# A change to a kernel

A Trainium2 kernel in raw Bass. Each change is traced through the code before it is run; then its result is given, and at the end why.

## The inputs

From the reference program:

~~~python
kernel_name = 'mk_xattn_seq_d1_seqx_r4_a8b0ba'
_drawn_inputs = setup_inputs
def setup_inputs(seed: int=0):
    np.random.seed(seed)
    _w = jnp.asarray
    def _rec_inputs():
        import jax
        import jax.numpy as jnp
        _rk = jax.random.key(seed)
        x = -0.0003929 + 0.9999 * jax.random.normal(jax.random.fold_in(_rk, 1), (1, 2048, 256), jnp.float32)
        _lenS = 2048 - jax.random.randint(jax.random.fold_in(_rk, 7), (1,), 0, max(1, 2048 // 4) + 1, jnp.int32)
        _lenS2 = 1601 - jax.random.randint(jax.random.fold_in(_rk, 8), (1,), 0, max(1, 1601 // 4) + 1, jnp.int32)
        _ctx_1024P = jax.random.normal(jax.random.fold_in(_rk, 11), (1, 16, 256), jnp.float32)
        _ctx_1024c = jax.random.dirichlet(jax.random.fold_in(_rk, 511), 0.3 * jnp.ones((16,), jnp.float32), (1, 1601))
        _ctx_1024t = jnp.einsum('bsk,bkd->bsd', _ctx_1024c, _ctx_1024P)
        _ctx_1024t = _ctx_1024t * jax.lax.rsqrt(jnp.mean(jnp.square(_ctx_1024t)) + 1e-12) * 0.953939
        ctx_1024 = 0.000227908 + 0.99994 * (_ctx_1024t + 0.3 * jax.random.normal(jax.random.fold_in(_rk, 611), (1, 1601, 256), jnp.float32))
        itok_BxS_0_255 = jax.random.randint(jax.random.fold_in(_rk, 12), (1, 2048), 0, 64, jnp.int32)
        return (x, ctx_1024, itok_BxS_0_255)
    x, ctx_1024, itok_BxS_0_255 = _rec_inputs()
    def _L0_xattn_setup():
        import jax, jax.numpy as jnp
        import numpy as np
        import math
        EPS_RMS = 1.1920929e-07
        EPS_DEN = 1e-06
        def rmsnorm(x, gamma):
            ms = jnp.mean(x * x, axis=-1, keepdims=True)
            return x * jax.lax.rsqrt(ms + EPS_RMS) * gamma
        key = jax.random.key(seed)
        ks = jax.random.split(key, 8)
        B, T, K, D = (4, 1024, 64, 256)
        x_tokens = jax.random.normal(ks[0], (B, T, D), dtype=jnp.float32)
        ctx = jax.random.normal(ks[1], (B, K, D), dtype=jnp.float32)
        idx = jnp.sort(jax.random.randint(ks[2], (B, T), 0, K), axis=-1)
        s = 1.0 / math.sqrt(D)
        Wq = jax.random.normal(ks[3], (D, D), dtype=jnp.float32) * s
        Wk = jax.random.normal(ks[4], (D, D), dtype=jnp.float32) * s
        Wv = jax.random.normal(ks[5], (D, D), dtype=jnp.float32) * s
        Wo = jax.random.normal(ks[6], (D, D), dtype=jnp.float32) * s
        return {'x_tokens': x_tokens, 'ctx': ctx, 'ctx_index_per_token': idx, 'gamma_q': jnp.ones((D,), jnp.float32), 'gamma_kv': jnp.ones((D,), jnp.float32), 'Wq': Wq, 'Wk': Wk, 'Wv': Wv, 'Wo': Wo}
    _L0_xattn_all = _L0_xattn_setup()
    _L0_xattn_in = {k: v for k, v in _L0_xattn_all.items() if k in ('gamma_q', 'gamma_kv', 'Wq', 'Wk', 'Wv', 'Wo')}
    del _L0_xattn_all
    return {'x': x, 'ctx_1024': ctx_1024, 'itok_BxS_0_255': itok_BxS_0_255, 'L0_xattn_gamma_q': _L0_xattn_in['gamma_q'], 'L0_xattn_gamma_kv': _L0_xattn_in['gamma_kv'], 'L0_xattn_Wq': _L0_xattn_in['Wq'], 'L0_xattn_Wk': _L0_xattn_in['Wk'], 'L0_xattn_Wv': _L0_xattn_in['Wv'], 'L0_xattn_Wo': _L0_xattn_in['Wo']}
def setup_inputs(seed=0):
    import zlib
    import numpy as np
    out = dict(_drawn_inputs(seed))
    spreads = {'L0_xattn_gamma_q': (1.0, 0.2), 'L0_xattn_gamma_kv': (1.0, 0.2)}
    factors = {}
    for name, (base, spread) in spreads.items():
        noise = np.random.default_rng([zlib.crc32(name.encode()), seed]).standard_normal(out[name].shape)
        drawn = base * np.exp(spread * noise) if base else spread * noise
        out[name] = jnp.asarray(drawn.astype(out[name].dtype))
    for name, factor in factors.items():
        out[name] = (out[name] * factor).astype(out[name].dtype)
    return out
~~~

## The kernel

This version passes the check below. Parts that the changes do not touch are left out, as marked.

~~~python
from contextlib import ExitStack
import numpy as np
import concourse.bass as bass
from concourse import mybir
F32 = mybir.dt.float32
F32R = mybir.dt.float32r
I32 = mybir.dt.int32
ALU = mybir.AluOpType
ACT = mybir.ActivationFunctionType
AX_X = mybir.AxisListType.X
P = 128
EPS_RMS = 1.1920929e-07
EPS_DEN = 1e-06
HEADS = 16
NEIGHBOURS = 3
KEYS = 1601
HALF = P // 2
BLOCKS = -(-(KEYS + 1) // HALF)
ALIAS = BLOCKS * HALF - 1
ROWS = BLOCKS * HALF + 2
def local_attention(nc, x, x_t, ctx, ctx_t, index_row, index_cols, gamma_q, gamma_kv, wq_t, wkv_t, wo_t, y):
    T, D = x.shape
    HD = D // HEADS
    C = D // P
    PAIR = 2 * P
    PAIRS = T // PAIR
    LAST = PAIRS - 1
    ND = NEIGHBOURS * D
    G = 2 * ND
    NH = 2 * NEIGHBOURS * HEADS
    BOUND = EPS_DEN * HD
    SQUARE_SCALE = (BOUND / D) ** 0.5
    with ExitStack() as stack:
        def sb(name, shape, dt=F32):
            return stack.enter_context(nc.sbuf_tensor(name, shape, dt))
        def sem(name):
            return stack.enter_context(nc.semaphore(name))
# ... lines 38 to 41 left out
        gkv = sb("gkv", [P, C])
# ... lines 43 to 52 left out
        cx = sb("cx", [P, NEIGHBOURS, D])
        cx_sq = sb("cx_sq", [P, D])
# ... lines 55 to 66 left out
        xt = sb("xt", [P, 2, C, PAIR])
        x_sq = sb("x_sq", [P, D])
        bound = sb("bound", [P, T // P])
        onehot = sb("onehot", [P, T], F32R)
        q = sb("q", [P, 2, 2, D])
        prod = sb("prod", [P, G])
        score = sb("score", [P, NH])
        weight = sb("weight", [P, NH])
        total = sb("total", [P, 2 * HEADS])
        total_b = sb("total_b", [P, 2 * HEADS])
        inverse = sb("inverse", [P, 2 * HEADS])
        weight_n = sb("weight_n", [P, NH])
        wv = sb("wv", [P, 2, G])
        part = sb("part", [P, 2, D])
        o = sb("o", [P, 2, 2, D])
        o_t = sb("o_t", [P, 2, C, PAIR])
        y_sb = sb("y_sb", [P, 2, 2, D])
        far_key = sb("far_key", [P, 1])
# ... lines 85 to 88 left out
        far_k = sb("far_k", [P, PAIRS, G])
        far_v = sb("far_v", [P, PAIRS, G])
        ps_k = stack.enter_context(nc.psum_tensor("ps_k", [P, G], F32))
        ps_v = stack.enter_context(nc.psum_tensor("ps_v", [P, G], F32))
        ps_qy = stack.enter_context(nc.psum_tensor("ps_qy", [P, 2, D], F32))
        ps_t = stack.enter_context(nc.psum_tensor("ps_t", [P, C, PAIR], F32))
        in_index_part = sem("in_index_part")
        in_cx = sem("in_cx")
        in_cx_t = sem("in_cx_t")
        in_index = sem("in_index")
        in_index_rest = sem("in_index_rest")
# ... lines 100 to 130 left out
        q_copied = sem("q_copied")
        bound_ready = sem("bound_ready")
        k_picked = sem("k_picked")
        v_picked = sem("v_picked")
        multiplied = sem("multiplied")
        scored = sem("scored")
        weighed = sem("weighed")
        totalled = sem("totalled")
        bounded = sem("bounded")
        inverted = sem("inverted")
        normalised = sem("normalised")
        v_weighed = sem("v_weighed")
        half_summed = sem("half_summed")
# ... lines 144 to 147 left out
        y_copied = sem("y_copied")
# ... lines 149 to 162 left out
        far_rows_squared = sem("far_rows_squared")
# ... lines 164 to 176 left out
        far_k_joined = sem("far_k_joined")
        far_v_joined = sem("far_v_joined")
        near_steps = dict(tg=cx_tg_ready, squared=rows_squared, mean=mean_ready, root=root_ready,
                          root_inv=root_inv_ready, ratio=ratio_ready, root_2=root_2_ready, rescale=rescale_ready,
                          projected=projected, scaled=scaled_ready, rounded=rounded, table=table_ready)
        far_steps = dict(tg=far_cx_tg_ready, squared=far_rows_squared, mean=far_mean_ready, root=far_root_ready,
                         root_inv=far_root_inv_ready, ratio=far_ratio_ready, root_2=far_root_2_ready,
                         rescale=far_rescale_ready, projected=far_projected, scaled=far_scaled, rounded=far_rounded,
                         table=far_table_ready)
# ... lines 186 to 192 left out
        TABLE_STEPS = 2 * NEIGHBOURS
        FAR_LOADS = 3 * 16
        def reach(eng, semaphore, value):
            if not isinstance(value, int) or value > 0:
                eng.wait_ge(semaphore, value)
        BANK = 512
        last_t = ps_k[:, 0:D].rearrange("p (c t) -> p c t", c=C)
        last_y = [ps_k[:, BANK:BANK + D], ps_k[:, 2 * BANK:2 * BANK + D]]
        @block.sync
        def _(sp):
            sp.dma_start(index_part[:], index_cols).then_inc(in_index_part, 16)
            sp.dma_start(cx[0:HALF], ctx3[0:HALF]).then_inc(in_cx, 16)
            sp.dma_start(cx[HALF:P], ctx3[0:HALF]).then_inc(in_cx, 16)
            sp.dma_start(wkv[:, :, 0:D], wkv_t_tiles[:, :, 0:D]).then_inc(in_k, 16)
            sp.dma_start(wq[:], wq_t.rearrange("(c p) n -> p c n", p=P)).then_inc(in_q, 16)
            def load(p):
                if p >= 2:
                    sp.wait_ge(in_x[p % 2], 32 * (p // 2))
                    sp.wait_ge(q_ready, p - 1)
                sp.dma_start(xt[:, p % 2], x_t_tiles[:, :, p * PAIR:(p + 1) * PAIR]).then_inc(in_x[p % 2], 16)
                sp.dma_start(xs[:, 2 * p:2 * p + 2], x_tiles[:, 2 * p:2 * p + 2]).then_inc(in_x[p % 2], 16)
            def store(p):
                sp.wait_ge(finished, p + 1)
                sp.dma_start(y_tiles[:, 2 * p:2 * p + 2], xs[:, 2 * p:2 * p + 2]).then_inc(stored, 16)
            load(0)
            sp.dma_start(wkv[:, :, D:2 * D], wkv_t_tiles[:, :, D:2 * D]).then_inc(in_v, 16)
            load(1)
            sp.dma_start(index_all[:, PAIR:T], index_row[:, PAIR:T].broadcast_to([P, T - PAIR])).then_inc(in_index_rest, 16)
            sp.dma_start(wo[:], wo_t.rearrange("(c p) n -> p c n", p=P)).then_inc(in_o, 16)
            sp.wait_ge(beyond_ready, 1)
            is_beyond = sp.value_load(beyond[0:1, 0:1], min_val=0, max_val=1)
            with sp.If(is_beyond > 0):
                sp.wait_ge(in_cx, 32)
                sp.wait_ge(in_cx_t, 32)
                with sp.Fori(1, BLOCKS) as b:
                    sp.wait_ge(far_table_ready, (b - 1) * TABLE_STEPS + 1)
                    sp.dma_start(cx_t[:], ctx_t_tiles[:, :, bass.ds(b * HALF, HALF + 2)]).then_inc(far_in, 16)
                    sp.dma_start(cx[0:HALF], ctx3[bass.ds(b * HALF, HALF)]).then_inc(far_in, 16)
                    sp.dma_start(cx[HALF:P], ctx3[bass.ds(b * HALF, HALF)]).then_inc(far_in, 16)
                sp.wait_ge(far_table_ready, (BLOCKS - 1) * TABLE_STEPS + 1)
                sp.dma_start(cx_t[:], ctx_t_tiles[:, :, 0:HALF + 2]).then_inc(far_in, 16)
                sp.dma_start(cx[0:HALF], ctx3[0:HALF]).then_inc(far_in, 16)
                sp.dma_start(cx[HALF:P], ctx3[0:HALF]).then_inc(far_in, 16)
            for p in range(PAIRS):
                if p + 2 <= LAST:
                    load(p + 2)
                if p >= 1:
                    store(p - 1)
            for a in range(2):
                sp.wait_ge(last_finished, a + 1)
                n = 2 * LAST + a
                sp.dma_start(y_tiles[:, n], xs[:, n]).then_inc(stored, 16)
            sp.wait_ge(stored, 16 * (PAIRS + 1))
        @block.scalar
        def _(act):
            act.dma_start(cx_t[:], ctx_t_tiles[:, :, 0:HALF + 2]).then_inc(in_cx_t, 16)
            act.dma_start(gkv[:], gamma_kv).then_inc(in_cx_t, 16)
            act.dma_start(gq[:], gamma_q).then_inc(in_q, 16)
            act.dma_start(index_all[:, 0:PAIR], index_row[:, 0:PAIR].broadcast_to([P, PAIR])).then_inc(in_index, 16)
            def row_roots(arrived, count, steps, n):
                act.wait_ge(arrived, count)
                for j in range(NEIGHBOURS):
                    reach(act, steps["squared"], n * NEIGHBOURS + j)
                    nc.scalar.activation(cx_sq[:], cx[:, j], ACT.Square,
                                         accum_out=sums[:, j:j + 1]).then_inc(steps["squared"], 1)
                act.wait_ge(steps["mean"], n + 1)
                nc.scalar.activation(root[:], mean[:], ACT.Sqrt).then_inc(steps["root"], 1)
            def round_table(kv, steps, n):
                for j in range(NEIGHBOURS):
                    act.wait_ge(steps["scaled"], n * TABLE_STEPS + kv * NEIGHBOURS + j + 1)
                    nc.scalar.activation(table[:, kv, j * D:(j + 1) * D], scaled[:, kv, j * D:(j + 1) * D],
                                         ACT.Copy).then_inc(steps["rounded"], 1)
            act.wait_ge(beyond_ready, 1)
            is_beyond = act.value_load(beyond[0:1, 0:1], min_val=0, max_val=1)
            with act.If(is_beyond > 0):
                act.wait_ge(in_cx, 32)
                nc.scalar.activation(cx_sq[:, 0:1], cx[:, 0, 0:1], ACT.Square).then_inc(far_rows_squared, 1)
                with act.Fori(1, BLOCKS) as b:
                    row_roots(far_in, b * FAR_LOADS, far_steps, b - 1)
                    round_table(0, far_steps, b - 1)
                    round_table(1, far_steps, b - 1)
                act.wait_ge(far_in, BLOCKS * FAR_LOADS)
                act.wait_ge(far_rows_squared, 1 + (BLOCKS - 1) * NEIGHBOURS)
            row_roots(in_cx, 32, near_steps, 0)
            def squares(p):
                act.wait_ge(in_x[p % 2], 32 * (p // 2 + 1))
                for n in (2 * p, 2 * p + 1):
                    reach(act, bound_ready, n)
                    nc.scalar.activation(x_sq[:], xs[:, n], ACT.Square, scale=SQUARE_SCALE,
                                         accum_out=bound[:, n:n + 1]).then_inc(bound_ready, 1)
            def copy_q(p):
                act.wait_ge(q_ready, p + 1)
                reach(act, multiplied, p - 1)
                nc.scalar.activation(q[:, p % 2], ps_qy[:], ACT.Copy).then_inc(q_copied, 1)
            def copy_turned(p):
                act.wait_ge(turned, p + 1)
                reach(act, y_ready, p - 1)
                nc.scalar.activation(o_t[:, p % 2], ps_t[:], ACT.Copy).then_inc(turned_copied, 1)
            def copy_y(p):
                act.wait_ge(y_ready, p + 1)
                reach(act, finished, p - 1)
                nc.scalar.activation(y_sb[:, p % 2], ps_qy[:], ACT.Copy).then_inc(y_copied, 1)
            round_table(0, near_steps, 0)
            copy_q(0)
            squares(0)
            round_table(1, near_steps, 0)
            copy_q(1)
            squares(1)
            for p in range(PAIRS + 1):
                if p >= 2:
                    copy_y(p - 2)
                if 1 <= p <= LAST:
                    copy_turned(p - 1)
                if p + 2 <= LAST:
                    copy_q(p + 2)
                    squares(p + 2)
            act.wait_ge(last_turned, 1)
            nc.scalar.activation(o_t[:, LAST % 2, :, 0:P], ps_t[:, :, 0:P], ACT.Copy).then_inc(last_turned_copied[0], 1)
        @block.vector
        def _(dve):
            def scale_context(arrived, count, steps):
                dve.wait_ge(arrived, count)
                for c in range(C):
                    first = cx_t[:, c, 0:HALF]
                    around = bass.AP(tensor=first.tensor, offset=first.offset,
                                     ap=[first.ap[0], [1, NEIGHBOURS], [0, 2], [1, HALF]])
                    nc.vector.tensor_scalar(cx_tg[:, c], around, gkv[:, c:c + 1], None,
                                            ALU.mult).then_inc(steps["tg"], 1)
            def invert_norm(steps, n):
                dve.wait_ge(steps["squared"], (n + 1) * NEIGHBOURS + (steps is far_steps))
                nc.vector.tensor_scalar(mean[:], sums[:], 1.0 / D, EPS_RMS, ALU.mult, ALU.add).then_inc(steps["mean"], 1)
                dve.wait_ge(steps["root"], n + 1)
                nc.vector.reciprocal(root_inv[:], root[:]).then_inc(steps["root_inv"], 1)
                dve.wait_ge(steps["root_inv"], n + 1)
                nc.vector.tensor_tensor(ratio[:], mean[:], root_inv[:], ALU.mult).then_inc(steps["ratio"], 1)
                dve.wait_ge(steps["ratio"], n + 1)
                nc.vector.tensor_tensor(root_2[:], root[:], ratio[:], ALU.add).then_inc(steps["root_2"], 1)
                dve.wait_ge(steps["root_2"], n + 1)
                nc.vector.reciprocal(rescale[:], root_2[:]).then_inc(steps["rescale"], 1)
                dve.wait_ge(steps["rescale"], n + 1)
            def fill_table(kv, steps, n):
                ps = (ps_k, ps_v)[kv]
                first = n * TABLE_STEPS + kv * NEIGHBOURS
                for j in range(NEIGHBOURS):
                    dve.wait_ge(steps["projected"], n * 4 + kv * 2 + j // 2 + 1)
                    nc.vector.tensor_scalar(scaled[:, kv, j * D:(j + 1) * D], ps[:, j * D:(j + 1) * D],
                                            rescale[:, j:j + 1], 2.0, ALU.mult, ALU.mult).then_inc(steps["scaled"], 1)
                for j in range(NEIGHBOURS):
                    at = slice(j * D, (j + 1) * D)
                    dve.wait_ge(steps["rounded"], first + j + 1)
                    nc.vector.tensor_tensor(table[HALF:P, kv, at], scaled[HALF:P, kv, at],
                                            table[HALF:P, kv, at].bitcast(F32), ALU.subtract).then_inc(steps["table"], 1)
# ... lines 345 to 359 left out
            def find(first, end):
                nc.vector.tensor_scalar(onehot[:, first:end], index_all[:, first:end], key[:, 0:1], None,
                                        ALU.is_equal).then_inc(onehot_ready, 1)
            dve.wait_ge(beyond_ready, 1)
            is_beyond = dve.value_load(beyond[0:1, 0:1], min_val=0, max_val=1)
            with dve.If(is_beyond > 0):
# ... lines 366 to 374 left out
                with dve.Fori(1, BLOCKS) as b:
                    scale_context(far_in, b * FAR_LOADS, far_steps)
                    nc.vector.tensor_scalar(far_key[:], far_key[:], float(HALF), None, ALU.add).then_inc(far_key_ready, 1)
                    dve.wait_ge(far_key_ready, b + 1)
                    invert_norm(far_steps, b - 1)
                    fill_table(0, far_steps, b - 1)
                    fill_table(1, far_steps, b - 1)
                    with dve.Fori(0, PAIRS) as p:
                        pair_index = index_all[:, bass.ds(p * PAIR, PAIR)]
                        nc.vector.tensor_scalar(far_alias[:], pair_index, -1.0, ALIAS + 1.0, ALU.is_equal,
                                                ALU.mult).then_inc(far_alias_ready, 1)
                        dve.wait_ge(far_alias_ready, (b - 1) * PAIRS + p + 1)
                        nc.vector.scalar_tensor_tensor(out=far_index[:], in0=pair_index, scalar=KEYS + 1.0,
                                                       in1=far_alias[:], op0=ALU.min, op1=ALU.add).then_inc(far_index_ready, 1)
                        dve.wait_ge(far_index_ready, (b - 1) * PAIRS + p + 1)
                        nc.vector.tensor_scalar(far_onehot[:], far_index[:], far_key[:, 0:1], None,
                                                ALU.is_equal).then_inc(far_onehot_ready, 1)
                        dve.wait_ge(far_picked, (b - 1) * PAIRS + p + 1)
                        for far, ps in ((far_k, ps_k), (far_v, ps_v)):
                            at = far[:, bass.ds(p, 1)].rearrange("p a g -> p (a g)")
                            nc.vector.tensor_tensor(at, at, ps[:], ALU.add).then_inc(far_added, 1)
                dve.wait_ge(far_added, 1 + 2 * PAIRS * (BLOCKS - 1))
                dve.wait_ge(far_in, BLOCKS * FAR_LOADS)
            scale_context(in_cx_t, 32, near_steps)
            dve.wait_ge(in_q, 32)
            for c in range(C):
                nc.vector.tensor_scalar(wq[:, c], wq[:, c], gq[:, c:c + 1], None, ALU.mult).then_inc(wq_ready, 1)
            dve.wait_ge(in_index, 16)
            find(0, PAIR)
            invert_norm(near_steps, 0)
            fill_table(0, near_steps, 0)
            by_pair = "p (a j d) -> p a j d"
            def add_far(ps, far, p, before, count, done):
                with dve.If(is_beyond > 0):
                    dve.wait_ge(before, count)
                    nc.vector.tensor_tensor(ps[:], ps[:], far[:, p], ALU.add).then_inc(done, 1)
                    dve.wait_ge(done, p + 1)
            def score_keys(p):
                dve.wait_ge(k_picked, p + 1)
                dve.wait_ge(q_copied, p + 1)
                reach(dve, scored, p)
                add_far(ps_k, far_k, p, k_picked, p + 1, far_k_joined)
                nc.vector.tensor_tensor(prod[:].rearrange(by_pair, a=2, j=NEIGHBOURS),
                                        ps_k[:].rearrange(by_pair, a=2, j=NEIGHBOURS),
                                        q[:, p % 2].unsqueeze(2).to_broadcast([P, 2, NEIGHBOURS, D]),
                                        ALU.mult).then_inc(multiplied, 1)
                dve.wait_ge(multiplied, p + 1)
                reach(dve, weighed, p)
                nc.vector.tensor_reduce(score[:], prod[:].rearrange("p (n d) -> p n d", d=HD), AX_X,
                                        ALU.add).then_inc(scored, 1)
                dve.wait_ge(scored, p + 1)
                nc.vector.scalar_tensor_tensor(out=weight[:], in0=score[:], scalar=0.0, in1=score[:], op0=ALU.max,
                                               op1=ALU.mult).then_inc(weighed, 1)
                dve.wait_ge(weighed, p + 1)
                nc.vector.tensor_reduce(total[:].rearrange("p (a h) -> p a h", a=2),
                                        weight[:].rearrange("p (a j h) -> p a h j", a=2, j=NEIGHBOURS), AX_X,
                                        ALU.add).then_inc(totalled, 1)
                dve.wait_ge(totalled, p + 1)
                dve.wait_ge(bound_ready, 2 * p + 2)
                nc.vector.scalar_tensor_tensor(out=total_b[:].rearrange("p (a h) -> p a h", a=2),
                                               in0=bound[:, 2 * p:2 * p + 2].unsqueeze(2).to_broadcast([P, 2, HEADS]),
                                               scalar=BOUND * EPS_RMS,
                                               in1=total[:].rearrange("p (a h) -> p a h", a=2), op0=ALU.add,
                                               op1=ALU.max).then_inc(bounded, 1)
                dve.wait_ge(bounded, p + 1)
                nc.vector.reciprocal(inverse[:], total_b[:]).then_inc(inverted, 1)
                dve.wait_ge(inverted, p + 1)
                nc.vector.tensor_tensor(weight_n[:].rearrange("p (a j h) -> p a j h", a=2, j=NEIGHBOURS),
                                        weight[:].rearrange("p (a j h) -> p a j h", a=2, j=NEIGHBOURS),
                                        inverse[:].rearrange("p (a h) -> p a h", a=2).unsqueeze(2).to_broadcast([P, 2, NEIGHBOURS, HEADS]),
                                        ALU.mult).then_inc(normalised, 1)
            def weigh_values(p):
                dve.wait_ge(normalised, p + 1)
                dve.wait_ge(v_picked, p + 1)
                reach(dve, summed, p - 1)
                add_far(ps_v, far_v, p, v_picked, p + 1, far_v_joined)
                nc.vector.tensor_tensor(wv[:, p % 2].rearrange("p (n d) -> p n d", d=HD),
                                        ps_v[:].rearrange("p (n d) -> p n d", d=HD),
                                        weight_n[:].unsqueeze(2).to_broadcast([P, NH, HD]),
                                        ALU.mult).then_inc(v_weighed, 1)
            score_keys(0)
            fill_table(1, near_steps, 0)
            dve.wait_ge(in_index_rest, 16)
            find(PAIR, T)
            weigh_values(0)
            for p in range(1, PAIRS):
                score_keys(p)
                weigh_values(p)
            w = wv[:, LAST % 2].rearrange(by_pair, a=2, j=NEIGHBOURS)
            dve.wait_ge(v_weighed, PAIRS)
            dve.wait_ge(summed, LAST)
            dve.wait_ge(turned, LAST - 1)
            for a in range(2):
                nc.vector.tensor_tensor(part[:, a], w[:, a, 0], w[:, a, 1], ALU.add).then_inc(last_half_summed, 1)
                dve.wait_ge(last_half_summed, a + 1)
                nc.vector.tensor_tensor(o[:, LAST % 2, a], part[:, a], w[:, a, 2], ALU.add).then_inc(last_summed, 1)
            dve.wait_ge(last_turned, 2)
            nc.vector.tensor_copy(o_t[:, LAST % 2, :, P:PAIR], last_t[:]).then_inc(last_turned_copied[1], 1)
            for a in range(2):
                dve.wait_ge(last_y_ready, a + 1)
                n = 2 * LAST + a
                nc.vector.tensor_tensor(xs[:, n], xs[:, n], last_y[a], ALU.add).then_inc(last_finished, 1)
        @block.gpsimd
        def _(pool):
            nc.gpsimd.memset(ident[:], 0.0).then_inc(ident_zero, 1)
            nc.gpsimd.iota(key_int[:], [[0, 1]], base=0, channel_multiplier=1).then_inc(key_int_ready, 1)
            pool.wait_ge(ident_zero, 1)
            nc.gpsimd.affine_select(out=ident[:], in_=ident[:], compare_op=ALU.not_equal, fill=1.0, base=0,
                                    pattern=[[-1, P]], channel_multiplier=1).then_inc(ident_ready, 1)
            def sum_neighbours(p):
                pool.wait_ge(v_weighed, p + 1)
                reach(pool, summed, p)
                w = wv[:, p % 2].rearrange(by_pair_pool, a=2, j=NEIGHBOURS)
                nc.gpsimd.tensor_tensor(part[:], w[:, :, 0], w[:, :, 1], ALU.add).then_inc(half_summed, 1)
                pool.wait_ge(half_summed, p + 1)
                reach(pool, turned, p - 1)
                nc.gpsimd.tensor_tensor(o[:, p % 2], part[:], w[:, :, 2], ALU.add).then_inc(summed, 1)
            def add_x(p):
                pool.wait_ge(y_copied, p + 1)
                nc.gpsimd.tensor_tensor(xs[:, 2 * p:2 * p + 2], xs[:, 2 * p:2 * p + 2], y_sb[:, p % 2],
                                        ALU.add).then_inc(finished, 1)
            by_pair_pool = "p (a j d) -> p a j d"
            for p in range(PAIRS + 1):
                if 1 <= p <= LAST:
                    sum_neighbours(p - 1)
                if p >= 2:
                    add_x(p - 2)
        @block.tensor
        def _(pe):
            def project_context(kv, steps, n):
                ps = (ps_k, ps_v)[kv]
                pe.wait_ge(steps["tg"], (n + 1) * C)
                for j in range(NEIGHBOURS):
                    for c in range(C):
                        rows = cx_tg[:, c, j].rearrange("p a v -> p (a v)")
                        last = nc.tensor.matmul(ps[:, j * D:(j + 1) * D], rows, wkv[:, c, kv * D:(kv + 1) * D],
                                                start=c == 0, stop=c == C - 1)
                    if j > 0:
                        last.then_inc(steps["projected"], 1)
            def pick(ps, onehots, kv):
                for a in range(2):
                    at = a * ND
                    while at < (a + 1) * ND:
                        end = min((a + 1) * ND, (at // BANK + 1) * BANK)
                        last = nc.tensor.matmul(ps[:, at:end], onehots[:, a * P:(a + 1) * P],
                                                table[:, kv, at - a * ND:end - a * ND], start=True, stop=True)
                        at = end
                return last
            def project_q(p):
                pe.wait_ge(in_x[p % 2], 32 * (p // 2 + 1))
                if p == 0:
                    pe.wait_ge(wq_ready, C)
                reach(pe, q_copied, p)
                reach(pe, y_copied, p - 3)
                for a in range(2):
                    for c in range(C):
                        last = nc.tensor.matmul(ps_qy[:, a], xt[:, p % 2, c, a * P:(a + 1) * P], wq[:, c],
                                                start=c == 0, stop=c == C - 1)
                last.then_inc(q_ready, 1)
            def pick_keys(p):
                pe.wait_ge(onehot_ready, 1 if p == 0 else 2)
                reach(pe, multiplied, p)
                pick(ps_k, onehot[:, p * PAIR:(p + 1) * PAIR], 0).then_inc(k_picked, 1)
            def pick_values(p):
                reach(pe, v_weighed, p)
                pick(ps_v, onehot[:, p * PAIR:(p + 1) * PAIR], 1).then_inc(v_picked, 1)
            def turn(p):
                pe.wait_ge(summed, p + 1)
                reach(pe, turned_copied, p)
                for a in range(2):
                    for c in range(C):
                        last = nc.tensor.transpose(ps_t[:, c, a * P:(a + 1) * P], o[:, p % 2, a, c * P:(c + 1) * P], ident[:])
                last.then_inc(turned, 1)
            def project_out(p):
                pe.wait_ge(turned_copied, p + 1)
                pe.wait_ge(q_copied, min(p + 4, PAIRS))
                reach(pe, y_copied, p)
                if p == 0:
                    pe.wait_ge(in_o, 16)
                for a in range(2):
                    for c in range(C):
                        last = nc.tensor.matmul(ps_qy[:, a], o_t[:, p % 2, c, a * P:(a + 1) * P], wo[:, c],
                                                start=c == 0, stop=c == C - 1)
                last.then_inc(y_ready, 1)
# ... lines 559 to 564 left out
            with pe.If(is_beyond > 0):
                pe.wait_ge(in_v, 16)
                with pe.Fori(1, BLOCKS) as b:
                    pe.wait_ge(far_added, (b - 1) * (2 * PAIRS) + 1)
                    project_context(0, far_steps, b - 1)
                    project_context(1, far_steps, b - 1)
                    with pe.Fori(0, PAIRS) as p:
                        pe.wait_ge(far_table_ready, b * TABLE_STEPS + 1)
                        pe.wait_ge(far_onehot_ready, (b - 1) * PAIRS + p + 1)
                        pe.wait_ge(far_added, ((b - 1) * PAIRS + p) * 2 + 1)
                        pick(ps_k, far_onehot, 0)
                        pick(ps_v, far_onehot, 1).then_inc(far_picked, 1)
                pe.wait_ge(far_added, 1 + 2 * PAIRS * (BLOCKS - 1))
            project_context(0, near_steps, 0)
            project_q(0)
            pe.wait_ge(table_ready, NEIGHBOURS)
            pick_keys(0)
            pe.wait_ge(in_v, 16)
            project_context(1, near_steps, 0)
            project_q(1)
            pe.wait_ge(table_ready, TABLE_STEPS)
            pick_values(0)
            for p in range(PAIRS):
                if p >= 2:
                    project_out(p - 2)
                if p + 1 <= LAST:
                    pick_keys(p + 1)
                if 1 <= p <= LAST:
                    turn(p - 1)
                if p + 2 <= LAST:
                    project_q(p + 2)
                if p + 1 <= LAST:
                    pick_values(p + 1)
            project_out(LAST - 1)
            pe.wait_ge(turned_copied, LAST)
            pe.wait_ge(multiplied, PAIRS)
            for a in range(2):
                pe.wait_ge(last_summed, a + 1)
                for c in range(C):
                    to = ps_t[:, c, 0:P] if a == 0 else last_t[:, c]
                    last = nc.tensor.transpose(to, o[:, LAST % 2, a, c * P:(c + 1) * P], ident[:])
                last.then_inc(last_turned, 1)
# ... lines 607 to 612 left out
def kernel(x, ctx_1024, itok_BxS_0_255, L0_xattn_gamma_q, L0_xattn_gamma_kv, L0_xattn_Wq, L0_xattn_Wk, L0_xattn_Wv,
# ... lines 614 to 636 left out
    args = {n: nc.dram_tensor(n, a.shape, mybir.dt.from_np(a.dtype), kind="ExternalInput").ap()
            for n, a in arrays.items()}
    y = nc.dram_tensor("y", x[0].shape, F32, kind="ExternalOutput").ap()
# ... lines 640 to 643 left out
~~~

## The check

Each version is built for the chip and then run in the instruction-level simulator with its race detector on. The run must end, and the outputs must be finite and agree with the reference within bounds. A version can fail by a data race, a semaphore race, a deadlock, NaN or inf, wrong values, a read of memory that it has not written, or a refusal by the build. The simulator fills memory that was never written with NaN and refuses most reads of bytes that still belong to an earlier tile. The race detector takes semaphore waits and drains, with what follows from them, as order. Queue order serves between TensorE's matmuls and transposes, except in the row-tile case below; on another engine it does not order a compute instruction's write after an earlier compute instruction's read, whatever the distance. It also counts as data races, when nothing orders them, two engines on one PSUM bank and 32-partition quadrant, reads included; two matmuls from different row tiles of one tiling mode into one bank and quadrant; and two Pool instructions in which different Q7 cores both read or both write the same 16 partitions, the cores being counted from each operand's start partition. A wait on an engine's compute instruction covers its earlier compute instructions. Most reads of SBUF or PSUM bytes last written under another tensor's name are refused, padding included.

## Change 1, to the kernel above

~~~diff
--- before.py
+++ after.py
@@ -70,12 +70,13 @@
         onehot = sb("onehot", [P, T], F32R)
         q = sb("q", [P, 2, 2, D])
         prod = sb("prod", [P, G])
-        score = sb("score", [P, NH])
+        score = sb("score", [P, 2, NH])
+        positive = sb("positive", [P, NH])
         weight = sb("weight", [P, NH])
         total = sb("total", [P, 2 * HEADS])
         total_b = sb("total_b", [P, 2 * HEADS])
         inverse = sb("inverse", [P, 2 * HEADS])
-        weight_n = sb("weight_n", [P, NH])
+        weight_n = sb("weight_n", [P, 2, NH])
         wv = sb("wv", [P, 2, G])
         part = sb("part", [P, 2, D])
         o = sb("o", [P, 2, 2, D])
@@ -134,6 +135,7 @@
         v_picked = sem("v_picked")
         multiplied = sem("multiplied")
         scored = sem("scored")
+        clipped = sem("clipped")
         weighed = sem("weighed")
         totalled = sem("totalled")
         bounded = sem("bounded")
@@ -196,8 +198,10 @@
             if not isinstance(value, int) or value > 0:
                 eng.wait_ge(semaphore, value)
         BANK = 512
-        last_t = ps_k[:, 0:D].rearrange("p (c t) -> p c t", c=C)
-        last_y = [ps_k[:, BANK:BANK + D], ps_k[:, 2 * BANK:2 * BANK + D]]
+        last_t = ps_v[:, 0:D].rearrange("p (c t) -> p c t", c=C)
+        last_y = [ps_v[:, BANK:BANK + D], ps_v[:, 2 * BANK:2 * BANK + D]]
+        def values_bank(p):
+            return ps_k if p == LAST else ps_v
         @block.sync
         def _(sp):
             sp.dma_start(index_part[:], index_cols).then_inc(in_index_part, 16)
@@ -233,11 +237,11 @@
                 sp.dma_start(cx_t[:], ctx_t_tiles[:, :, 0:HALF + 2]).then_inc(far_in, 16)
                 sp.dma_start(cx[0:HALF], ctx3[0:HALF]).then_inc(far_in, 16)
                 sp.dma_start(cx[HALF:P], ctx3[0:HALF]).then_inc(far_in, 16)
-            for p in range(PAIRS):
+            for p in range(PAIRS + 1):
                 if p + 2 <= LAST:
                     load(p + 2)
-                if p >= 1:
-                    store(p - 1)
+                if p >= 2:
+                    store(p - 2)
             for a in range(2):
                 sp.wait_ge(last_finished, a + 1)
                 n = 2 * LAST + a
@@ -292,17 +296,26 @@
                 act.wait_ge(y_ready, p + 1)
                 reach(act, finished, p - 1)
                 nc.scalar.activation(y_sb[:, p % 2], ps_qy[:], ACT.Copy).then_inc(y_copied, 1)
+            def weigh(p):
+                act.wait_ge(scored, 2 * p + 2)
+                reach(act, weighed, p)
+                nc.scalar.activation(positive[:], score[:, p % 2], ACT.Relu).then_inc(clipped, 1)
+                act.wait_ge(clipped, p + 1)
+                reach(act, normalised, p)
+                nc.scalar.activation(weight[:], positive[:], ACT.Square).then_inc(weighed, 1)
             round_table(0, near_steps, 0)
             copy_q(0)
             squares(0)
             round_table(1, near_steps, 0)
             copy_q(1)
             squares(1)
-            for p in range(PAIRS + 1):
-                if p >= 2:
-                    copy_y(p - 2)
-                if 1 <= p <= LAST:
-                    copy_turned(p - 1)
+            for p in range(PAIRS + 3):
+                if 1 <= p <= PAIRS:
+                    weigh(p - 1)
+                if p >= 4:
+                    copy_y(p - 4)
+                if 3 <= p <= LAST + 2:
+                    copy_turned(p - 3)
                 if p + 2 <= LAST:
                     copy_q(p + 2)
                     squares(p + 2)
@@ -404,31 +417,37 @@
             invert_norm(near_steps, 0)
             fill_table(0, near_steps, 0)
             by_pair = "p (a j d) -> p a j d"
-            def add_far(ps, far, p, before, count, done):
+            def join_far(p):
                 with dve.If(is_beyond > 0):
-                    dve.wait_ge(before, count)
-                    nc.vector.tensor_tensor(ps[:], ps[:], far[:, p], ALU.add).then_inc(done, 1)
-                    dve.wait_ge(done, p + 1)
-            def score_keys(p):
+                    if p <= LAST:
+                        dve.wait_ge(k_picked, p + 1)
+                        nc.vector.tensor_tensor(ps_k[:], ps_k[:], far_k[:, p], ALU.add).then_inc(far_k_joined, 1)
+                        dve.wait_ge(far_k_joined, p + 1)
+                    if p >= 2:
+                        dve.wait_ge(v_picked, p - 1)
+                        ps = values_bank(p - 2)
+                        nc.vector.tensor_tensor(ps[:], ps[:], far_v[:, p - 2], ALU.add).then_inc(far_v_joined, 1)
+                        dve.wait_ge(far_v_joined, p - 1)
+            def multiply_keys(p):
                 dve.wait_ge(k_picked, p + 1)
                 dve.wait_ge(q_copied, p + 1)
-                reach(dve, scored, p)
-                add_far(ps_k, far_k, p, k_picked, p + 1, far_k_joined)
+                reach(dve, scored, 2 * p)
                 nc.vector.tensor_tensor(prod[:].rearrange(by_pair, a=2, j=NEIGHBOURS),
                                         ps_k[:].rearrange(by_pair, a=2, j=NEIGHBOURS),
                                         q[:, p % 2].unsqueeze(2).to_broadcast([P, 2, NEIGHBOURS, D]),
                                         ALU.mult).then_inc(multiplied, 1)
+            def sum_heads(p, a):
                 dve.wait_ge(multiplied, p + 1)
-                reach(dve, weighed, p)
-                nc.vector.tensor_reduce(score[:], prod[:].rearrange("p (n d) -> p n d", d=HD), AX_X,
+                reach(dve, clipped, p - 1)
+                nc.vector.tensor_reduce(score[:, p % 2, a * NH // 2:(a + 1) * NH // 2],
+                                        prod[:, a * ND:(a + 1) * ND].rearrange("p (n d) -> p n d", d=HD), AX_X,
                                         ALU.add).then_inc(scored, 1)
-                dve.wait_ge(scored, p + 1)
-                nc.vector.scalar_tensor_tensor(out=weight[:], in0=score[:], scalar=0.0, in1=score[:], op0=ALU.max,
-                                               op1=ALU.mult).then_inc(weighed, 1)
+            def sum_weights(p):
                 dve.wait_ge(weighed, p + 1)
                 nc.vector.tensor_reduce(total[:].rearrange("p (a h) -> p a h", a=2),
                                         weight[:].rearrange("p (a j h) -> p a h j", a=2, j=NEIGHBOURS), AX_X,
                                         ALU.add).then_inc(totalled, 1)
+            def bound_total(p):
                 dve.wait_ge(totalled, p + 1)
                 dve.wait_ge(bound_ready, 2 * p + 2)
                 nc.vector.scalar_tensor_tensor(out=total_b[:].rearrange("p (a h) -> p a h", a=2),
@@ -436,35 +455,60 @@
                                                scalar=BOUND * EPS_RMS,
                                                in1=total[:].rearrange("p (a h) -> p a h", a=2), op0=ALU.add,
                                                op1=ALU.max).then_inc(bounded, 1)
+            def invert_total(p):
                 dve.wait_ge(bounded, p + 1)
                 nc.vector.reciprocal(inverse[:], total_b[:]).then_inc(inverted, 1)
+            def normalise(p):
                 dve.wait_ge(inverted, p + 1)
-                nc.vector.tensor_tensor(weight_n[:].rearrange("p (a j h) -> p a j h", a=2, j=NEIGHBOURS),
+                reach(dve, v_weighed, 2 * p - 2)
+                nc.vector.tensor_tensor(weight_n[:, p % 2].rearrange("p (a j h) -> p a j h", a=2, j=NEIGHBOURS),
                                         weight[:].rearrange("p (a j h) -> p a j h", a=2, j=NEIGHBOURS),
                                         inverse[:].rearrange("p (a h) -> p a h", a=2).unsqueeze(2).to_broadcast([P, 2, NEIGHBOURS, HEADS]),
                                         ALU.mult).then_inc(normalised, 1)
-            def weigh_values(p):
+            def weigh_values(p, a):
                 dve.wait_ge(normalised, p + 1)
                 dve.wait_ge(v_picked, p + 1)
                 reach(dve, summed, p - 1)
-                add_far(ps_v, far_v, p, v_picked, p + 1, far_v_joined)
-                nc.vector.tensor_tensor(wv[:, p % 2].rearrange("p (n d) -> p n d", d=HD),
-                                        ps_v[:].rearrange("p (n d) -> p n d", d=HD),
-                                        weight_n[:].unsqueeze(2).to_broadcast([P, NH, HD]),
+                nc.vector.tensor_tensor(wv[:, p % 2, a * ND:(a + 1) * ND].rearrange("p (n d) -> p n d", d=HD),
+                                        values_bank(p)[:, a * ND:(a + 1) * ND].rearrange("p (n d) -> p n d", d=HD),
+                                        weight_n[:, p % 2, a * NH // 2:(a + 1) * NH // 2].unsqueeze(2).to_broadcast([P, NH // 2, HD]),
                                         ALU.mult).then_inc(v_weighed, 1)
-            score_keys(0)
-            fill_table(1, near_steps, 0)
-            dve.wait_ge(in_index_rest, 16)
-            find(PAIR, T)
-            weigh_values(0)
-            for p in range(1, PAIRS):
-                score_keys(p)
-                weigh_values(p)
+            for p in range(PAIRS):
+                join_far(p)
+                multiply_keys(p)
+                sum_heads(p, 0)
+                if p >= 1:
+                    sum_weights(p - 1)
+                sum_heads(p, 1)
+                if p == 0:
+                    fill_table(1, near_steps, 0)
+                    dve.wait_ge(in_index_rest, 16)
+                    find(PAIR, T)
+                if p >= 1:
+                    bound_total(p - 1)
+                if p >= 2:
+                    weigh_values(p - 2, 0)
+                if p >= 1:
+                    invert_total(p - 1)
+                if p >= 2:
+                    weigh_values(p - 2, 1)
+                if p >= 1:
+                    normalise(p - 1)
+            join_far(LAST + 1)
+            weigh_values(LAST - 1, 0)
+            sum_weights(LAST)
+            weigh_values(LAST - 1, 1)
+            bound_total(LAST)
+            invert_total(LAST)
+            normalise(LAST)
+            join_far(LAST + 2)
+            weigh_values(LAST, 0)
+            weigh_values(LAST, 1)
             w = wv[:, LAST % 2].rearrange(by_pair, a=2, j=NEIGHBOURS)
-            dve.wait_ge(v_weighed, PAIRS)
             dve.wait_ge(summed, LAST)
             dve.wait_ge(turned, LAST - 1)
             for a in range(2):
+                dve.wait_ge(v_weighed, 2 * LAST + a + 1)
                 nc.vector.tensor_tensor(part[:, a], w[:, a, 0], w[:, a, 1], ALU.add).then_inc(last_half_summed, 1)
                 dve.wait_ge(last_half_summed, a + 1)
                 nc.vector.tensor_tensor(o[:, LAST % 2, a], part[:, a], w[:, a, 2], ALU.add).then_inc(last_summed, 1)
@@ -482,7 +526,7 @@
             nc.gpsimd.affine_select(out=ident[:], in_=ident[:], compare_op=ALU.not_equal, fill=1.0, base=0,
                                     pattern=[[-1, P]], channel_multiplier=1).then_inc(ident_ready, 1)
             def sum_neighbours(p):
-                pool.wait_ge(v_weighed, p + 1)
+                pool.wait_ge(v_weighed, 2 * p + 2)
                 reach(pool, summed, p)
                 w = wv[:, p % 2].rearrange(by_pair_pool, a=2, j=NEIGHBOURS)
                 nc.gpsimd.tensor_tensor(part[:], w[:, :, 0], w[:, :, 1], ALU.add).then_inc(half_summed, 1)
@@ -525,7 +569,7 @@
                 if p == 0:
                     pe.wait_ge(wq_ready, C)
                 reach(pe, q_copied, p)
-                reach(pe, y_copied, p - 3)
+                reach(pe, y_copied, p - 5)
                 for a in range(2):
                     for c in range(C):
                         last = nc.tensor.matmul(ps_qy[:, a], xt[:, p % 2, c, a * P:(a + 1) * P], wq[:, c],
@@ -536,8 +580,11 @@
                 reach(pe, multiplied, p)
                 pick(ps_k, onehot[:, p * PAIR:(p + 1) * PAIR], 0).then_inc(k_picked, 1)
             def pick_values(p):
-                reach(pe, v_weighed, p)
-                pick(ps_v, onehot[:, p * PAIR:(p + 1) * PAIR], 1).then_inc(v_picked, 1)
+                if p == LAST:
+                    pe.wait_ge(multiplied, PAIRS)
+                else:
+                    reach(pe, v_weighed, 2 * p)
+                pick(values_bank(p), onehot[:, p * PAIR:(p + 1) * PAIR], 1).then_inc(v_picked, 1)
             def turn(p):
                 pe.wait_ge(summed, p + 1)
                 reach(pe, turned_copied, p)
@@ -547,7 +594,7 @@
                 last.then_inc(turned, 1)
             def project_out(p):
                 pe.wait_ge(turned_copied, p + 1)
-                pe.wait_ge(q_copied, min(p + 4, PAIRS))
+                pe.wait_ge(q_copied, min(p + 6, PAIRS))
                 reach(pe, y_copied, p)
                 if p == 0:
                     pe.wait_ge(in_o, 16)
@@ -585,19 +632,24 @@
             pe.wait_ge(table_ready, TABLE_STEPS)
             pick_values(0)
             for p in range(PAIRS):
-                if p >= 2:
-                    project_out(p - 2)
+                if p >= 4:
+                    project_out(p - 4)
                 if p + 1 <= LAST:
                     pick_keys(p + 1)
-                if 1 <= p <= LAST:
-                    turn(p - 1)
+                if p >= 3:
+                    turn(p - 3)
                 if p + 2 <= LAST:
                     project_q(p + 2)
-                if p + 1 <= LAST:
-                    pick_values(p + 1)
+                if p == LAST:
+                    pick_values(LAST)
+                if p >= 2:
+                    pick_values(p - 1)
+            for p in (LAST - 3, LAST - 2):
+                project_out(p)
+                turn(p + 1)
             project_out(LAST - 1)
             pe.wait_ge(turned_copied, LAST)
-            pe.wait_ge(multiplied, PAIRS)
+            pe.wait_ge(v_weighed, 2 * LAST)
             for a in range(2):
                 pe.wait_ge(last_summed, a + 1)
                 for c in range(C):
~~~

### Trace

1. The hunks, in order.
   - Buffers: `score` and `weight_n` get two slots, `positive` is new, and a `clipped` semaphore is added.
   - `last_t` and `last_y` move from `ps_k` to `ps_v`. `values_bank(p)` gives `ps_k` for p == LAST and `ps_v` otherwise.
   - SP stores one trip later.
   - ACT gains `weigh` (Relu, then Square) and runs `copy_y` and `copy_turned` two trips later.
   - DVE: `add_far` becomes `join_far`, and scoring is cut into halves. `scored` and `v_weighed` now count 2 per pair, and weighing runs two trips behind.
   - Pool waits `2 * p + 2`.
   - PE: `project_q`, `pick_values`, `project_out` and the loop order change. The tail waits on `v_weighed`.

2. Constants: T=2048, PAIR=256, PAIRS=8, LAST=7, D=256, ND=768, G=1536, NH=96. `ps_k` and `ps_v` hold 1536 fp32 each, three 2 KiB banks. Two `[P, G]` tensors, `ps_qy` and `ps_t` make 3+3+1+1 = 8 banks, unchanged. SBUF grows by about 1.1 KiB a partition, which is small.

3. New operands. `activation(positive, score[:, p % 2], ACT.Relu)` and the Square read and write SBUF fp32 on ScalarE, which is legal. `tensor_reduce` over `prod[:, a*768:(a+1)*768]` gives 48 heads, and `score[:, p % 2, a*48:(a+1)*48]` has 48 elements. The `wv` half is 768 = 48 × 16. The shapes agree.

4. Could the Relu read an unwritten score? `act.wait_ge(scored, 2 * p + 2)` waits for both halves of pair p. Slot reuse: `sum_heads(p)` waits `clipped` ≥ p-1, that is, the Relu of pair p-2, which used the same slot. `prod` reuse: `multiply_keys(p)` waits `scored` ≥ 2p. These are ordered.

5. Small DVE buffers (`weight`, `total`, `total_b`, `inverse`). `weigh(p)` waits `normalised` ≥ p before the Square overwrites `weight`. `sum_weights(p)` then waits `weighed` ≥ p+1, so it lies after `normalise(p-1)` has finished, and so after the earlier reads of `total`, `total_b` and `inverse`. `weight_n` slot: `reach(dve, v_weighed, 2 * p - 2)` covers both halves of pair p-2. This suspicion closes on those two waits.

6. Does the early schedule block?
   - Before the loop, PE issues keys 0 and values 0.
   - DVE trip 0 multiplies keys 0 (`k_picked` 1, `q_copied` 1), sums both halves and runs `fill_table(1)`, whose `projected` comes from the PE prologue.
   - PE trip 0: keys 1 needs `multiplied` 1, and `project_q(2)` needs `q_copied` 2.
   - DVE trip 1: `sum_weights(0)` needs `weighed` 1, given by ACT trip 1 after `copy_q(2)`.
   - PE trip 2 `pick_values(1)` needs `v_weighed` 2, given by DVE trip 2 `weigh_values(0, ·)`.
   - Nothing blocks.

7. A middle trip, p=4. PE `project_out(0)` needs `turned_copied` 1 (ACT trip 3) and `q_copied` 6 (ACT trip 3 `copy_q(5)`, fed by PE trip 3). `project_q(6)` needs `y_copied` 1 from ACT trip 4 `copy_y(0)`, which needs only `y_ready` 1. Pool's `add_x(0)` sits before `sum_neighbours(2)`. It is released by that same `copy_y(0)`, and `turn(2)` comes only in PE trip 5. Trips 5 and 6 repeat this with numbers one and two higher: `project_q(7)` needs `y_copied` 2 from `copy_y(1)`. No cycle appears up to trip 6.

8. The order of value picks on PE. In the loop, `if p >= 2: pick_values(p - 1)` issues pairs 1, 2, 3, 4, 5 in trips 2 to 6. With pair 0 that makes `v_picked` = 6 after trip 6. In trip 7 the lines are `if p == LAST: pick_values(LAST)` first and `pick_values(p - 1)` second. So pair 7 is picked before pair 6: `v_picked` 7 comes from pair 7 (into `ps_k`), and 8 comes from pair 6 (into `ps_v`).

9. Do the consumers allow for that swap? `weigh_values(p, a)` still says `dve.wait_ge(v_picked, p + 1)`. For p=6 the count is 7, which pair 7's pick meets. It then reads `values_bank(6)` = `ps_v`, whose writer for pair 6 is the pick that brings the count to 8. The wait does not cover that pick.

10. Could another wait order `pick_values(6)` before `weigh_values(6, 0)`?
    - DVE waits there are `normalised` ≥ 7 (DVE's own chain through ACT's `weigh(6)`), `v_picked` ≥ 7 and `summed` ≥ 5 (Pool, from pair 4).
    - ACT's `weigh(6)` waits on `scored`, `weighed`, `clipped` and `normalised`, none of them set by this pick. Earlier ACT waits in its stream concern q, y and turned tiles of PE instructions issued before it; `turn(5)` and later, which would cover it, are awaited by ACT only at loop trip 8, after `weigh(7)`.
    - `join_far(8)` waits `v_picked` ≥ 7 as well, and only inside the If.
    - Pair 6's pick itself waits `v_weighed` ≥ 12, which `weigh_values(5, 1)` reaches.
    
    No path leads from that pick to the read.

11. Timing of the two. `pick_values(7)` is let go by `multiplied` ≥ 8, and the DVE read cannot start before that pick has ended. PE then goes straight to the three-bank matmuls of pair 6 as soon as `v_weighed` is 12, the last increment before `normalise(6)` and `weigh_values(6, 0)` on DVE. So the read of `ps_v[:, 0:768]` meets those matmul writes with no order, or reads the data of pair 5. The PSUM page of the Trainium skill counts a TensorE write beside a VectorE read of one bank and quadrant as a collision. The stale data alone would also give wrong values.

12. Does trip 7 get that far? PE trip 7 needs `project_out(3)`: `turned_copied` 4 from ACT trip 6, and `turn(3)` in PE trip 6. `turn(4)` needs `summed` 5: Pool's `add_x(2)` needs `y_copied` 3 (ACT trip 6, after `project_out(2)` in PE trip 6), then `v_weighed` 10 from DVE trip 6. All of these come. `pick_values(7)` follows. The run reaches the race.

13. Remaining places, briefly. `last_t` in `ps_v` waits `v_weighed` ≥ 14, which is both halves of pair 6, so the reuse is closed. `weigh_values(7, a)` waits `v_picked` 8, which covers both picks. `pick_values(7)` into `ps_k` waits for the last read by `multiplied` ≥ 8. The SP stores name pairs 0 to 6 once each, and `stored` still totals 9 × 16. The tail `project_out(4)`, `turn(5)`, `project_out(5)`, `turn(6)` needs `turned_copied` 5 and 6, which ACT trips 7 and 8 supply. Declarations left out do not touch this finding.

14. Weighing. One fault stands: pair 7's pick takes the count that `weigh_values(6, ·)` trusts, so DVE reads `ps_v` unordered with PE's pick of pair 6. It lies on every schedule, and it is met before any wrong output is compared. The forecast is a data race on `ps_v`, a PSUM bank conflict.

Verdict before the run: it fails with a data race (chance of passing: 4 in 100).

### Result

The version deadlocked.

~~~text
DeadlockException: Deadlock detected!
simulate(): machine quiescent with 7 timeline(s) still parked — deadlock:
  Core 0: PL waits for ACT, ACT waits for PE, PE waits for SP, SP waits for PL.
  The program has branches, so an instruction said to be still to come may never run.
  Core 0: PL is stuck at I-931 (TensorTensor, kernel.py:538): y_copied (Sem155) is 0 and must be >= 1. ACT I-318 (Activation, kernel.py:298) would add 1, but comes 9 instructions after I-304, where ACT is stuck; 6 more instructions would add to it.
  Core 0: ACT is stuck at I-304 (EventSemaphore, just before kernel.py:290): q_ready (Sem136) is 5 and must be >= 6. PE I-1153 (Matmult, kernel.py:575) would add 1, but comes 4 instructions after I-1149, where PE is stuck; 2 more instructions would add to it.
  Core 0: PE is stuck at I-1149 (EventSemaphore, just before kernel.py:575): in_x_odd (Sem110) is 64 and must be >= 96. SP I-125 (DMACopy, kernel.py:216) would add 16, but comes 2 instructions after I-122, where SP is stuck; 3 more instructions would add to it.
  Core 0: SP is stuck at I-122 (DMACopy, kernel.py:220): finished (Sem156) is 0 and must be >= 1. PL I-931 (TensorTensor, kernel.py:538) would add 1, but PL is stuck at it; 6 more instructions would add to it.
  Core 0: DVE is stuck at I-723 (TensorReduce, kernel.py:447): weighed (Sem144) is 3 and must be >= 4. ACT I-316 (Activation, kernel.py:305) would add 1, but comes 8 instructions after I-304, where ACT is stuck; 4 more instructions would add to it.
~~~

## Trying a fix

SP's wait for `finished` 1 is `store(0)`, issued in SP trip 2, before `load(5)` in trip 3. PE needs `load(5)`: `project_q(5)` waits for 32 * (5 // 2 + 1) = 96 on the odd input semaphore, now 64. ACT waits for its `q_ready` 6 in `copy_q(5)`, trip 3, before `copy_y(0)` in trip 4, which gives Pool's `add_x(0)` its `y_copied` 1. The change moved `copy_y` and `project_out` two trips later but the store only one. DVE's wait for `weighed` 4 follows from ACT. The repair moves the store one trip more, `store(p - 3)`, so all loads that `project_out(0)` needs are out first; moving outputs earlier would undo the pipeline. Steps 8 to 11 found a separate slip, the swapped value picks in trip 7; pair 6 must go first.

~~~diff
--- before.py
+++ after.py
@@ -238,9 +238,9 @@
                 sp.dma_start(cx[0:HALF], ctx3[0:HALF]).then_inc(far_in, 16)
                 sp.dma_start(cx[HALF:P], ctx3[0:HALF]).then_inc(far_in, 16)
-            for p in range(PAIRS + 1):
+            for p in range(PAIRS + 2):
                 if p + 2 <= LAST:
                     load(p + 2)
-                if p >= 2:
-                    store(p - 2)
+                if p >= 3:
+                    store(p - 3)
             for a in range(2):
                 sp.wait_ge(last_finished, a + 1)
@@ -641,8 +641,8 @@
                 if p + 2 <= LAST:
                     project_q(p + 2)
+                if p >= 2:
+                    pick_values(p - 1)
                 if p == LAST:
                     pick_values(LAST)
-                if p >= 2:
-                    pick_values(p - 1)
             for p in (LAST - 3, LAST - 2):
                 project_out(p)
~~~

`store(0)` now follows `load(5)`, and `project_out(0)` precedes `project_q(6)`, so each later store likewise waits only on loads already issued. Ten trips store pairs 0 to 6 once, so `stored` still reaches 9 × 16. With pair 6 picked first, `v_picked` 7 covers it, and its own wait, `v_weighed` 12, comes from `weigh_values(5, 1)` in DVE trip 7. The remaining risk is a fault in the unseen tail or far path that the deadlock hid; the recounted printed waits close. Chance of passing: 88 in 100.

The patched version passed the check.

The run confirms that the two hunks together pass the check; the patched version was not run on a chip. The patch cures the fault: the store's lag now matches the output's, and the pipeline stays. It gives up letting `store(p)` stand one trip earlier in SP's queue. By the code, placing all the stores behind `load(7)` would serve as well. No run tested either hunk alone, so the need for the pick swap rests on the code.

## Why change 1 failed

The rule is that each engine passes its waits in program order, so a store that waits for a result must not stand ahead of a load which earlier stages on the way to that result need.

Before the change, `store(0)` came after `load(3)`, and both `project_out(0)` and `copy_y(0)` came in trip 2, ahead of `project_q(4)` and `copy_q(4)`. No store waited for a later load.

A chip would hang too, since no increment can break the cycle.

The trace in hindsight. Step 7 went wrong. It took "ACT trip 3 `copy_q(5)`, fed by PE trip 3" as given and said "No cycle appears up to trip 6". It never asked what lets `project_q(5)` start: its wait on `in_x`, fed by SP. Step 13 looked at the SP stores only to count them. Step 12's "All of these come" and "The run reaches the race" fall with this, as do step 14's claims that one fault stands and that it lies on every schedule.

The swap in steps 8 to 10 is sound by the code, but it lies beyond the deadlock, and no run reached it. The patched version does not have it: its trip 7 issues `pick_values(6)` before `pick_values(LAST)`, so the count that `weigh_values(6, 0)` trusts comes from pair 6.

To carry over. When a change delays a pipeline's result by some trips, walk the DMA queue as well: a store waiting for that result must not stand ahead of a load that earlier stages on the way to it need. Check each load's position against the trip in which the store's condition can first be met.
